# A change to a kernel

A Trainium2 kernel in raw Bass. Each change is traced through the code before it is run; then its result is given, and at the end why.

## The inputs

The reference program's inputs, by name, type and shape:

~~~text
x: float32 [4, 512, 256]
cond_1024: float32 [4, 256]
L0_cond_Wc: float32 [256, 1536]
L0_cond_bc: float32 [1536]
L0_cond_Wq: float32 [256, 256]
L0_cond_bq: float32 [256]
L0_cond_Wk: float32 [256, 256]
L0_cond_bk: float32 [256]
L0_cond_Wv: float32 [256, 256]
L0_cond_bv: float32 [256]
L0_cond_Wo: float32 [256, 256]
L0_cond_bo: float32 [256]
L0_cond_W1: float32 [256, 1024]
L0_cond_b1: float32 [1024]
L0_cond_W2: float32 [1024, 256]
L0_cond_b2: float32 [256]
L1_cond_Wm: float32 [256, 1536]
L1_cond_bm: float32 [1536]
L1_cond_Lam_re: float32 [64]
L1_cond_Lam_im: float32 [64]
L1_cond_B_re: float32 [64, 256]
L1_cond_B_im: float32 [64, 256]
L1_cond_C_re: float32 [256, 64]
L1_cond_C_im: float32 [256, 64]
L1_cond_D_diag: float32 [256]
L1_cond_log_step: float32 [64]
L1_cond_Wc: float32 [256, 512]
L1_cond_bc: float32 [512]
L1_cond_W1: float32 [256, 1024]
L1_cond_b1: float32 [1024]
L1_cond_W2: float32 [1024, 256]
L1_cond_b2: float32 [256]
L2_cond_norm1_g: float32 [256]
L2_cond_norm1_b: float32 [256]
L2_cond_Wq: float32 [256, 256]
L2_cond_Wk: float32 [256, 256]
L2_cond_Wv: float32 [256, 256]
L2_cond_Wo: float32 [256, 256]
L2_cond_norm2_g: float32 [256]
L2_cond_norm2_b: float32 [256]
L2_cond_W1: float32 [256, 1024]
L2_cond_W2: float32 [1024, 256]
L2_cond_ada_W: float32 [256, 1536]
L2_cond_ada_b: float32 [1536]
L3_cond_ln_g: float32 [256]
L3_cond_ln_b: float32 [256]
L3_cond_W1: float32 [256, 256]
L3_cond_b1: float32 [256]
L3_cond_W2: float32 [256, 8192]
L3_cond_b2: float32 [8192]
~~~

## The kernel

This version passes the check below. Parts that the changes do not touch are left out, as marked.

~~~python
from contextlib import ExitStack
import concourse.bass as bass
from concourse import mybir
F32 = mybir.dt.float32
BF16 = mybir.dt.bfloat16
I32 = mybir.dt.int32
ACT = mybir.ActivationFunctionType
ALU = mybir.AluOpType
AX = mybir.AxisListType
P = 128
B, T, D = 4, 512, 256
TT = T // P
DH = D // P
NH, HD = 16, 16
F = 1024
FM = F // P
# ... lines 17 to 29 left out
NG = 16
NSTEP = NG * 16
# ... lines 32 to 35 left out
def attention_schedule(rope):
    s = {}
    def put(n, *task):
        s.setdefault(n, []).append(task)
    for b in range(B):
# ... lines 41 to 46 left out
        for half in range(2):
            q, k = (-56 + 6 * half, -54 + 6 * half) if first else ((o - 12, o - 5), (o + 8, o + 14))[half]
            for at, c in ((q, "Q"), (k, "K")):
                put(at, c, b, half)
                if rope:
                    put(at + (0 if first else 4 if at == o - 12 else 3), "R" + c, b, half)
                put(at + (1 if first else 5), "S" + c, b, half)
                put(at + (1 if first else 20), "W" + c, b, half)
        for g in range(4):
            put((-52, -52, -46, -8)[g] if first else o + (18, 35, 50, 66)[g], "FILL", b, g)
        put(64 * b + 1, "V", b, 0)
# ... lines 58 to 63 stand in the diff
        put(16 * G + 18, "O", G, 0)
        put(16 * G + 19, "OSAVE", G, 0)
        put(16 * G + 23, "OLOAD", G, 0)
        if G % 2:
            put(16 * G + 27, "RCP", G // 2, 0)
            put(16 * G + 28, "RSAVE", G // 2, 0)
# ... lines 70 to 74 left out
def build(nc, A, out):
    misc = {}
    scheds = [attention_schedule(False), attention_schedule(True)]
    for a, sched in enumerate(scheds):
        for n in sorted(sched):
            for task in sched[n]:
                if task[0] in MISC_KINDS:
                    misc[(a,) + task] = sum(1 for k in misc if k[0] == a)
# ... lines 83 to 88 stand in the diff
            return nc.dram_tensor(name, shape, dt, kind="Internal").ap()
# ... lines 90 to 96 stand in the diff
        bias_bc = sb("bias_bc", [P, 4, D])
        ident = sb("ident", [P, P])
        rot = sb("rot", [P, P])
        rope = sb("rope", [P, 2, T])
        rows = sb("rows", [NROWS, P])
        col = sb("col", [P, NROWS])
# ... lines 103 to 107 left out
        mbias = sb("mbias", [96, 512])
        mcol = sb("mcol", [P, 2, 4, 96])
        mod = sb("mod", [P, 6, 2, 2, B])
        st6 = sb("st6", [P, TT, 6])
        mv = sb("mv", [P, TT, 2])
        ve = sb("ve", [P, TT])
# ... lines 114 to 124 stand in the diff
            ap = U[:, at[0]:at[0] + words]
            at[0] += words
            assert at[0] <= UW, at[0]
            return ap if dt == F32 else ap.bitcast(dt)
        QP = [take(1024, BF16).rearrange("p (j t) -> p j t", j=4) for _ in range(4)]
        KP = [take(1024, BF16).rearrange("p (j t) -> p j t", j=4) for _ in range(4)]
# ... lines 131 to 142 left out
        at[0] = 0
# ... lines 144 to 153 left out
        s5B = take(512).rearrange("p (a n) -> p a n", a=2)
        s5C = take(512).rearrange("p (a k n) -> p a k n", a=2, k=2)
        s5W = take(512).rearrange("p (a n) -> p a n", a=2)
        s5t = take(512).rearrange("p (a n) -> p a n", a=2)
        Wm0 = PH[:, :, :, :].rearrange("p a b t -> p (a b t)")[:, 0:3072].rearrange("p (k n) -> p k n", k=2)
        at[0] = 0
# ... lines 160 to 172 stand in the diff
        c4 = sb("c4", [B, D])
        c4s = sb("c4s", [B, 8])
        lnc = sb("lnc", [P, 2, 32])
        h3 = sb("h3", [P, 2, 32])
        b2row = [U[:, 8192 + 1024 * r:8192 + 1024 * (r + 1)] for r in range(2)]
        wrow = [U[:, 10240 + 1024 * r:10240 + 1024 * (r + 1)] for r in range(2)]
        modf = sb("modf", [P, 2, 2, B])
        czero, czero2 = sb("czero", [P, 1]), sb("czero2", [P, 1])
# ... lines 181 to 192 left out
        ld_mlp = [sem(f"ld_mlp{i}") for i in range(3)]
# ... lines 194 to 209 left out
        ln_stats, ln_rstd, ln_done = sem("ln_stats"), sem("ln_rstd"), sem("ln_done")
        class Chain:
            def __init__(self, eng, s):
                self.eng, self.s, self.n = eng, s, 0
# ... lines 214 to 217 left out
        def column(name, i):
            return col[:, ROWS[name][0] + i:ROWS[name][0] + i + 1]
        def batch(b):
            return x[:, TT * b:TT * (b + 1), :]
        def bank(i, n=512):
            return PS[:, i, 0:n]
        def tiles(part):
            return range(TT) if part is None else range(2 * part, 2 * part + 2)
        def norm_stats(v, link, k, b, waits, part=None):
# ... lines 227 to 237 left out
        def norm_rstd(pool, link, k):
            pool.wait_ge(ln_stats, k + 1)
            link(pool.tensor_tensor(rs[:, 0, :], ve[:, :], mhalf[:, :], ALU.pow))
            link(pool.tensor_tensor(rs[:, 1, :], rs[:, 0, :], rs[:, 0, :], ALU.mult))
            link(pool.tensor_tensor(rs[:, 1, :], rs[:, 1, :], ve[:, :], ALU.mult))
            link(pool.tensor_scalar(rs[:, 1, :], rs[:, 1, :], -0.5, 1.5, ALU.mult, ALU.add))
            pool.tensor_tensor(rs[:, 2, :], rs[:, 0, :], rs[:, 1, :], ALU.mult).then_inc(ln_rstd, 1)
        def norm_apply(v, k, b, waits, part=None):
# ... lines 246 to 251 left out
            if part != 0:
                ins.then_inc(ln_done, 1)
        def turn(pe, dst, half, src=None):
            for t in range(TT):
                s_ = xnorm[:, t, half * P:(half + 1) * P] if src is None else src(t)
# ... lines 257 to 291 left out
        def save_gates(sp, i):
            l = MOD_L[i]
            sp.wait_ge(mod_row, i + 1)
            sp.dma_start(d_gate[l, 0], mrow_f[32:32 + B, 0:D]).then_inc(gate_saved, 16)
            sp.dma_start(d_gate[l, 1], mrow_f[64:64 + B, D:2 * D]).then_inc(gate_saved, 16)
# ... lines 297 to 306 left out
        class Attention:
            def __init__(self, a, before):
                self.a, self.before, self.sched = a, before, scheds[a]
                n = f"a{a}_"
                self.st_full, self.st_read = sem(n + "st_full"), sem(n + "st_read")
                self.sm_full, self.sm_free = sem(n + "sm_full"), sem(n + "sm_free")
                self.pv_done, self.o_free = sem(n + "pv_done"), sem(n + "o_free")
                self.m_full, self.m_free = sem(n + "misc_full"), sem(n + "misc_free")
                self.split = [sem(n + f"split{i}") for i in range(2)]
                (self.saved, self.filled, self.mset, self.osaved, self.oloaded, self.sloaded, self.rsaved,
                 self.rloaded) = moved
                self.b0 = B * a
                self.rec, self.y = sem(n + "rec"), sem(n + "y")
                self.mlp = None
                self.xd = sem(n + "x_done")
                self.init = sem(n + "init")
                self.norm0 = 0 if a == 0 else 16
# ... lines 324 to 332 left out
            def lead(self):
                return self.tasks(-100, LEAD)
            def tail(self):
                return self.tasks(TAIL + 1, 1000)
            def pe_task(self, pe):
                def misc_done(ins):
                    ins.then_inc(self.m_full, 1)
                def task(kind, b, i):
# ... lines 341 to 379 left out
            def pe(self, pe):
                for s, n in self.before:
                    pe.wait_ge(s, n)
                for n in self.steps(self.pe_task(pe)):
# ... lines 384 to 404 left out
                    if n % 4 == 1 and 0 <= (n - 5) // 4 < NG * 4:
                        m = (n - 5) // 4
                        b, g, kt = m // 16, m // 4 % 4, m % 4
                        pe.wait_ge(self.st_read, 4 * m + 4)
# ... lines 409 to 416 left out
            def act_task(self, act):
                def task(kind, b, i):
                    if kind == "T":
# ... lines 420 to 425 left out
                        nc.scalar.activation(XN[:, b % 2, i, :], bank(7), ACT.Identity, bias=mod[:, m, 0, i, b:b + 1],
                                             scale=mod[:, m, 1, i, b:b + 1]).then_inc(self.m_free, 1)
                    elif kind in ("Q", "K"):
# ... lines 429 to 432 left out
                        if self.a == 0:
                            bias = bq16[:, i:i + 1] if kind == "Q" else column("L0_bk", i)
                            ins = nc.scalar.activation(o, bank(7), ACT.Identity, bias=bias,
                                                       scale=1.0 / HD if kind == "Q" else 1.0)
# ... lines 437 to 439 left out
                    elif kind == "V" and self.a == 1:
# ... lines 441 to 443 left out
                        nc.scalar.activation(Vt[:, 2 * i:2 * i + 2, :, 0:HD],
                                             bank(7).rearrange("p (t h c) -> p t h c", t=2, h=NH),
                                             ACT.Copy).then_inc(self.m_free, 1)
                    elif kind == "O":
# ... lines 448 to 450 left out
                        nc.scalar.activation(Osb[b % 2], bank(6), ACT.Copy).then_inc(self.o_free, 1)
                return task
            def act(self, act):
                for n in self.steps(self.act_task(act)):
                    if 0 <= n < NSTEP:
                        m, j = n // 4, n % 4
                        act.wait_ge(self.st_full, n + 1)
                        if j == 0 and m >= 2:
                            act.wait_ge(self.pv_done, m - 1)
                        nc.scalar.activation(PH[:, m % 2, j, :], bank(n % 2), ACT.Exp).then_inc(self.st_read, 1)
            def split_part(self, eng, link, kind, b, i, rest):
# ... lines 462 to 475 left out
                eng.tensor_tensor(d[:, 2, :], rest, d[:, 1, :], ALU.subtract).then_inc(self.split[i], 1)
            def dve_task(self, v, link):
                def task(kind, b, i):
# ... lines 479 to 500 left out
                    elif kind in ("RQ", "RK"):
# ... lines 502 to 505 left out
                        v.tensor_tensor(rt[k], bank(7), rope[:, 1, :], ALU.mult).then_inc(self.m_free, 1)
# ... lines 507 to 515 left out
                    elif kind == "NORM":
                        v.wait_ge(self.oloaded[b % 2], 32 * (self.b0 + b // 2 + 1))
                        v.wait_ge(self.rloaded[b % 2], 16 * (self.b0 + b // 2 + 1))
                        if b >= 2:
                            v.wait_ge(self.m_full, self.idx("PJ", b // 2 - 1, 1) + 1)
# ... lines 521 to 524 left out
                    elif kind == "PJ":
# ... lines 526 to 528 left out
                        if b:
                            v.wait_ge(self.xd, 2 * b + i - 1)
                        if b == B - 1:
                            v.wait_ge(self.mlp.xd, 1)
# ... lines 533 to 550 left out
                        v.tensor_reduce(mx[:, G % 2, c:c + 2], PS[:, 2 + (w - 1) % 4:4 + (w - 1) % 4, :],
                                        AX.X, ALU.max).then_inc(self.sm_free, 1)
            def pool_task(self, pool, link):
                def task(kind, b, i):
                    if kind == "LNS":
                        if i:
# ... lines 557 to 562 stand in the diff
                        if self.a == 0 and i == 0:
                            pool.wait_ge(ld_gate[0], 16)
                            pool.wait_ge(ln_done, self.norm0 + b + 1)
                            link(pool.tensor_tensor(gate_bias[:, :], gates[:, 0, 0, b, :], bias_bc[:, 1, :], ALU.mult))
                            for t in range(TT):
                                ins = pool.tensor_tensor(x[:, TT * b + t, :], x[:, TT * b + t, :], gate_bias[:, :], ALU.add)
                            link(ins)
                        pool.wait_ge(self.m_free, self.idx(kind, b, i) + 1)
                        xs = x[:, TT * b + 2 * i:TT * b + 2 * i + 2, :]
                        pool.tensor_tensor(xs, xs, tsc[:, 2 * i:2 * i + 2, :], ALU.add).then_inc(self.xd, 1)
                return task
            def pool(self, pool, link):
                for n in self.steps(self.pool_task(pool, link)):
                    pass
            def sync_task(self, sp):
                def task(kind, b, i):
# ... lines 579 to 582 left out
                    elif kind == "FILL":
                        g = i
                        sp.wait_ge(self.saved[g // 2], 32 * (self.b0 + b + 1))
                        if b:
                            sp.wait_ge(self.st_full, 64 * (b - 1) + 16 * (g + 1))
                        q = d_parts[self.a, 4 * b + 2 * (g // 2)]
                        k = d_parts[self.a, 4 * b + 2 * (g // 2) + 1]
                        for dst, src, plan in ((QP[g], q, ("000", "11", "2")), (KP[g], k, ("012", "01", "0"))):
                            slot = 0
                            for pieces in plan:
                                for c in pieces:
                                    s_ = src[64 * (g % 2):64 * (g % 2) + 64, int(c), :].rearrange(
                                        "(j d) t -> d j t", j=4)
                                    sp.dma_start(dst[16 * slot:16 * slot + 16, :, :], s_).then_inc(self.filled[g], 16)
# ... lines 597 to 620 left out
                    elif kind == "RLOAD":
                        sp.wait_ge(self.rsaved[b % 2], 16 * (self.b0 + b // 2 + 1))
                        sp.dma_start(Oden[b % 2], d_rec[self.a, b].unsqueeze(1).to_broadcast([8, HD, T])).then_inc(
                            self.rloaded[b % 2], 16)
                return task
        def share(lead, slot):
            return lead[len(lead) * slot // (2 * FM):len(lead) * (slot + 1) // (2 * FM)]
        class MLP:
            def __init__(self, l, before, xready, norm0, b1, func, bias_row, after, t_free):
                self.l, self.before, self.xready, self.norm0 = l, before, xready, norm0
                self.b1, self.func, self.bias_row, self.after, self.t_free = b1, func, bias_row, after, t_free
                n = f"m{l}_"
# ... lines 633 to 638 stand in the diff
                pe.wait_ge(ln_done, self.norm0 + b + 1)
                for s_, n in self.t_free(b):
                    pe.wait_ge(s_, n)
                if b:
                    pe.wait_ge(self.t_out, 2 * b)
                for half in range(2):
                    turn(pe, self.t_bank(b, half), half).then_inc(self.t_full, 1)
            def pe(self, pe, fill, lead):
                for s_, n in self.before:
                    pe.wait_ge(s_, n)
                if self.l != 1:
                    self.pe_transposes(pe, 0)
                pe.wait_ge(ld_mlp[self.l], 32)
                for b in range(B):
                    pe.wait_ge(self.t_out, 2 * b + 2)
                    for m in range(FM):
                        q = FM * b + m
                        if q >= 2:
                            pe.wait_ge(self.h_free, q - 1)
# ... lines 658 to 660 left out
                        ins.then_inc(self.h_full, 1)
# ... lines 662 to 668 left out
                    if b:
                        pe.wait_ge(self.acc_free, b)
                    else:
                        pe.wait_ge(self.t_out, 2)
                    for m in range(FM):
# ... lines 674 to 676 left out
                        pe.wait_ge(self.h_free, FM * b + m + 1)
# ... lines 678 to 680 left out
                    ins.then_inc(self.w2, 1)
                    if b + 1 < B:
                        fill(0, b)
            def act(self, act, fill, lead):
                for b in range(B):
                    for m in range(FM):
                        act.wait_ge(self.h_full, FM * b + m + 1)
                        if m == 0 and b:
                            act.wait_ge(self.w2, b)
                        bias = column(self.b1, m) if self.b1 else 0.0
                        nc.scalar.activation(H[:, m, :], bank(4 + (FM * b + m) % 2), self.func,
                                             bias=bias).then_inc(self.h_free, 1)
                        if b == B - 1:
                            for task in share(lead, m):
                                task()
                    fill(b)
                for m in range(FM):
                    for task in share(lead, FM + m):
                        task()
            def dve_norm(self, v, link, b):
                s_, n = self.xready
                norm_stats(v, link, self.norm0 + b, b, [(s_, n * (b + 1))])
                norm_apply(v, self.norm0 + b, b, [(self.t_full, 2 * b)] if b else
                           [(s5.t_full, 2 * B)] if self.l == 1 else [])
            def dve_modulate(self, v, b):
                if b >= 2:
                    v.wait_ge(self.h_full, FM * (b - 1))
                m = 2 * self.l + 1
                for half in range(2):
                    v.wait_ge(self.t_full, 2 * b + half + 1)
                    v.tensor_scalar(XN[:, b % 2, half, :], self.t_bank(b, half), mod[:, m, 1, half, b:b + 1],
                                    mod[:, m, 0, half, b:b + 1], ALU.mult, ALU.add).then_inc(self.t_out, 1)
            def dve(self, v, link, side, fill, lead):
                if self.l != 1:
                    self.dve_modulate(v, 0)
                for b in range(B):
# ... lines 717 to 720 left out
                    if b + 1 < B:
# ... lines 722 to 726 left out
                        if b == 0 and self.l != 1:
                            for t in self.after.tail():
                                if t[0] == "NORM":
                                    self.after.dve_task(v, link)(*t)
                        side(b)
# ... lines 732 to 738 stand in the diff
                        v.wait_ge(self.after.xd, B if self.l == 1 else 2 * (B - 1))
                    if b == 1 and self.l != 1:
                        v.wait_ge(self.after.xd, 2 * B)
                    v.tensor_tensor(tsc[:, :, :], PS[:, 0:TT, 0:D],
                                    gates[:, self.l % 2, 1, b:b + 1, :].to_broadcast([P, TT, D]),
                                    ALU.mult).then_inc(self.acc_free, 1)
# ... lines 745 to 748 left out
            def pool(self, pool, link, fill, lead):
                for b in range(B):
                    if b + 1 < B:
                        norm_rstd(pool, link, self.norm0 + b + 1)
                        fill(b)
                    else:
                        for task in lead:
                            task()
                    if self.bias_row is not None:
                        link(pool.tensor_tensor(gate_bias[:, :], gates[:, self.l % 2, 1, b, :],
                                                bias_bc[:, self.bias_row, :], ALU.mult))
                        pool.wait_ge(ln_done, self.norm0 + b + 1)
                        for t in range(TT):
                            ins = pool.tensor_tensor(x[:, TT * b + t, :], x[:, TT * b + t, :], gate_bias[:, :], ALU.add)
                        link(ins)
                    pool.wait_ge(self.acc_free, b + 1)
                    pool.tensor_tensor(batch(b), batch(b), tsc[:, :, :], ALU.add).then_inc(self.xd, 1)
                    if b == 0 and self.l != 1:
# ... lines 767 to 772 stand in the diff
                self.t_full, self.t_out = sem("s_t_full"), sem("s_t_out")
                self.bu_full, self.bu_free = sem("s_bu_full"), sem("s_bu_free")
                self.scan, self.yprod = sem("s_scan"), sem("s_yprod")
                self.c_full, self.acc_free, self.xd = sem("s_c_full"), sem("s_acc_free"), sem("s_x_done")
            def pe(self, pe):
                for s_, n in self.before:
                    pe.wait_ge(s_, n)
                def inputs(b):
                    pe.wait_ge(self.t_out, 2 * b + 2)
# ... lines 782 to 788 left out
                def outputs(b):
                    pe.wait_ge(self.yprod, b + 1)
                    if b:
                        pe.wait_ge(self.acc_free, b)
# ... lines 793 to 810 left out
            def pe_transposes(self, pe, b):
                pe.wait_ge(ln_done, self.norm0 + b + 1)
                if b:
                    pe.wait_ge(self.t_out, 2 * b)
                for half in range(2):
                    turn(pe, bank(6 + half), half).then_inc(self.t_full, 1)
            def dve_norm(self, v, link, b):
                    s_, n = self.xready
                    norm_stats(v, link, self.norm0 + b, b, [(s_, n * (b + 1))])
                    norm_apply(v, self.norm0 + b, b, [(self.t_full, 2 * b)] if b else [(mlp0.t_full, 2 * B)])
                    self.dve_modulate(v, b)
            def dve_modulate(self, v, b):
                    if b >= 3:
                        v.wait_ge(self.c_full, b - 2)
                    for half in range(2):
                        v.wait_ge(self.t_full, 2 * b + half + 1)
                        v.tensor_scalar(XS[b % 3][:, half, :], bank(6 + half), mod[:, 2, 1, half, b:b + 1],
                                        mod[:, 2, 0, half, b:b + 1], ALU.mult, ALU.add).then_inc(self.t_out, 1)
            def dve(self, v, link):
                def result(b):
                    v.wait_ge(self.c_full, b + 1)
                    if b == 0:
                        v.wait_ge(ld_gate[1], 16)
                        v.wait_ge(mlp0.xd, B)
                    else:
                        v.wait_ge(self.xd, b)
                    v.tensor_tensor(tsc[:, :, :], PS[:, 0:TT, 0:D],
                                    gates[:, 1, 0, b:b + 1, :].to_broadcast([P, TT, D]),
                                    ALU.mult).then_inc(self.acc_free, 1)
                for b in range(B):
# ... lines 841 to 848 left out
                    v.tensor_tensor(bu[1], bank(5), SS, ALU.mult).then_inc(self.bu_free, 1)
# ... lines 850 to 865 left out
            def pool(self, pool, link):
                def add(b):
                    pool.wait_ge(self.acc_free, b + 1)
                    pool.tensor_tensor(batch(b), batch(b), tsc[:, :, :], ALU.add).then_inc(self.xd, 1)
                for b in range(B):
                    if b + 2 < B:
                        norm_rstd(pool, link, self.norm0 + b + 2)
                    elif b + 2 == B:
                        norm_rstd(pool, link, mlp1.norm0)
                    pool.wait_ge(self.scan, b + 1)
                    if b >= 2:
                        pool.wait_ge(self.c_full, b - 1)
                    pool.tensor_tensor(ysc[b % 2][0], yst[b % 2], CC, ALU.mult)
                    pool.tensor_tensor(ysc[b % 2][1], yst[b % 2], SS, ALU.mult).then_inc(self.yprod, 1)
                    if b:
                        add(b - 1)
                add(B - 1)
# ... lines 883 to 1013 left out
        def mod_simple(v, link, i, m, s_shift, s_scale, g=None, b_=None):
# ... lines 1015 to 1029 left out
        def fill0_pe(pe, slot, b):
            i, W, C, nchunk = SETS[b]
            if slot < 2 and b == 0:
                tail_pe(pe, att0, mlp0, slot)
            if slot == 0:
                pe.wait_ge(mlp0.t_out, 2 * b + 4)
                mod_rows(pe, i, W, C, nchunk, [(ld_mid, 16 * 4)])
            elif slot == 2:
                if b == 0:
                    pe.wait_ge(att0.m_free, PJ0)
                mod_turn(pe, i, nchunk)
# ... lines 1041 to 1059 left out
        def s5_matrices_pe(pe):
            pe.wait_ge(s5_pre, 1)
            pe.wait_ge(mlp0.h_free, FM * B)
            for a in range(2):
                for k in range(DH):
                    pe.transpose(PS[:, 4, (2 * a + k) * P:(2 * a + k + 1) * P], s5W[:, a, k * P:(k + 1) * P], ident[:, :])
                    ins = pe.transpose(PS[:, 5, (2 * a + k) * P:(2 * a + k + 1) * P], s5C[:, a, k, :], ident[:, :])
            ins.then_inc(s5_tr, 1)
        def s5_matrices_dve(v):
            v.wait_ge(s5_tr, 1)
            v.tensor_copy(BT, bank(4).rearrange("p (a k n) -> p a k n", a=2, k=2))
            v.tensor_scalar(CT[:, 0, :], PS[:, 5, 0:D], c_(M2SG), None, ALU.mult)
            v.tensor_scalar(CT[:, 1, :], PS[:, 5, D:2 * D], -2.0, None, ALU.mult).then_inc(s5_ready, 1)
# ... lines 1073 to 1083 left out
        def fill1_pe(pe, slot, b):
            pe.wait_ge(mlp1.t_out, 2 * b + 4)
# ... lines 1086 to 1101 left out
        def fill1_act(act, b):
            if b == 1:
                for m in range(2):
                    act.wait_ge(l3_h, 1)
                    nc.scalar.activation(h3[:, m, 0:B], PS[:, 7, m * 32:m * 32 + B], ACT.Gelu,
                                         bias=column("L3_b1", m)).then_inc(l3_hg, 1)
        def cond_norm(v, link):
# ... lines 1109 to 1112 left out
            v.tensor_scalar(c4[:, :], c4[:, :], c4s[:, 6:7], c4s[:, 1:2], ALU.subtract, ALU.mult).then_inc(l3_ready, 1)
# ... lines 1114 to 1133 left out
        def nothing(*_):
# ... lines 1135 to 1138 left out
        class Low:
            def __init__(self, before, xready):
                self.before, self.xready = before, xready
            def pe(self, pe):
                for s_, n in self.before:
                    pe.wait_ge(s_, n)
# ... lines 1145 to 1152 left out
                for b in range(B):
# ... lines 1154 to 1156 left out
                    for half in range(2):
                        turn(pe, bank(6 + half), half,
                             lambda t: x[:, TT * b + t, half * P:(half + 1) * P]).then_inc(f_t, 1)
# ... lines 1160 to 1195 left out
            def act(self, act):
                for b in range(B):
                    for h in range(DH):
                        q = 2 * b + h
                        act.wait_ge(f_y, q + 1)
                        nc.scalar.activation(gT[b][:, h, :], bank(q % 4), ACT.Gelu).then_inc(f_yo, 1)
            def dve(self, v, link):
# ... lines 1203 to 1207 left out
                for b in range(B):
                    for half in range(2):
                        v.wait_ge(f_t, 2 * b + half + 1)
                        v.tensor_copy(xT[b][:, half, :], bank(6 + half)).then_inc(f_to, 1)
# ... lines 1212 to 1217 left out
                for b in range(B):
                    v.wait_ge(f_o, b + 1)
                    v.tensor_tensor(batch(b), batch(b), PS[:, 0:TT, 0:D], ALU.add).then_inc(f_oo, 1)
            def sync(self, sp):
                for b in range(B):
                    sp.wait_ge(f_oo, b + 1)
                    sp.dma_start(out[b].rearrange("(t p) d -> p t d", p=P), batch(b)).then_inc(out_done, 16)
# ... lines 1225 to 1238 stand in the diff
        att0.mlp, att1.mlp = mlp0, mlp2
        def calls(task, tasks):
            return [lambda t=t: task(*t) for t in tasks]
        block = ctx.enter_context(nc.Block())
        @block.tensor
        def _(pe):
            setup_pe(pe)
            for t in att0.lead():
                att0.pe_task(pe)(*t)
            att0.pe(pe)
            def s5_first():
                pe.wait_ge(mod_ready, 4)
# ... lines 1251 to 1257 stand in the diff
                pe.wait_ge(mlp1.t_out, 2 * B)
            mlp1.pe(pe, lambda slot, b: fill1_pe(pe, slot, b),
                    [att1_first] + calls(att1.pe_task(pe), att1.lead()))
            att1.pe(pe)
            mlp2.pe(pe, lambda slot, b: tail_pe(pe, att1, mlp2, slot) if slot < 2 and b == 0 else None, [])
            low.pe(pe)
        @block.scalar
        def _(act):
            act.dma_start(ident[:, :], A["const_ident"]).then_inc(ld_const, 16)
            act.dma_start(batch(0), A["x"][0].rearrange("(t p) d -> p t d", p=P)).then_inc(ld_x[0], 16)
# ... lines 1268 to 1270 left out
            for k, name in enumerate(("L0_cond_bv", "L0_cond_bo", "L0_cond_b2", "L1_cond_b2")):
                act.dma_start(bias_bc[:, k, :], A[name].partition_broadcast(P)).then_inc(ld_bias, 16)
# ... lines 1273 to 1285 left out
        def _(v):
            link = Chain(v, dve_c)
            setup_dve(v, link)
            lead = att0.lead()
# ... lines 1290 to 1294 left out
            mod_simple(v, link, 0, 1, SHIFT2, SCALE2)
            v.tensor_copy(czero2[:, :], czero[:, :]).then_inc(mods_set, 1)
            setup_columns(v, link)
            for t in lead[4:]:
                att0.dve_task(v, link)(*t)
            att0.dve(v, link)
# ... lines 1301 to 1308 stand in the diff
                att1.set_ones(v, link)
            mlp1.dve(v, link, lambda b: cond_norm(v, link) if b == 0 else None,
                     lambda b: fill1_dve(v, link, b), calls(att1.dve_task(v, link), att1.lead()[:4]) +
                     [att1_ones] + calls(att1.dve_task(v, link), att1.lead()[4:]))
            att1.dve(v, link)
            mlp2.dve(v, link, nothing, nothing, [])
            low.dve(v, link)
        @block.gpsimd
        def _(pool):
            link = Chain(pool, pool_c)
            att0.set_ones(pool, link)
            pool.wait_ge(att0.init, 1)
# ... lines 1321 to 1332 left out
        def _(sp):
# ... lines 1334 to 1343 left out
            for b in range(1, B):
                sp.dma_start(batch(b), A["x"][b].rearrange("(t p) d -> p t d", p=P)).then_inc(ld_x[b], 16)
            save_gates(sp, 0)
            load_gates(sp, 0)
            lead = [t for t in att0.tasks(-100, 1000)]
            for t in lead[:len(att0.lead())]:
                att0.sync_task(sp)(*t)
            sp.dma_start(W1[:, :, :], view(A["L0_cond_W1"])).then_inc(ld_mlp[0], 16)
            sp.dma_start(W2[:, :, :], view(A["L0_cond_W2"])).then_inc(ld_mlp[0], 16)
# ... lines 1353 to 1364 left out
            sp.wait_ge(att0.pv_done, 4 * NG)
# ... lines 1366 to 1369 left out
            sp.wait_ge(att0.m_free, PJ0)
# ... lines 1371 to 1377 left out
                                         ld_bc, 16)
            for k, name in enumerate(("L2_cond_Wq", "L2_cond_Wk", "L2_cond_Wv", "L2_cond_Wo")):
                sp.dma_start(WA[:, k], view(A[name])).then_inc(ld_wa, 16)
            save_gates(sp, 1)
            load_mbias(sp, A["L1_cond_bc"], 1)
            load_gates(sp, 1)
# ... lines 1384 to 1390 stand in the diff
            load_gates(sp, 2)
            w3, b3 = view(A["L3_cond_W2"]), A["L3_cond_b2"]
            def load_ring(r):
                for j in range(4):
                    c = slice(2048 * j + 1024 * r, 2048 * j + 1024 * (r + 1))
                    sp.dma_start(ring[j], w3[:, :, c]).then_inc(ld_ring[r], 16)
                    sp.dma_start(b2row[r][32 * j:32 * j + 32, :], b3[c].partition_broadcast(32)).then_inc(ld_b2[r], 16)
            sp.wait_ge(mlp1.t_full, 2)
            sp.wait_ge(s5.c_full, B)
# ... lines 1400 to 1408 left out
            for j in range(4):
                sp.dma_start(raw_a1[:, j], d_low[j].rearrange("b (h d r) -> d b h r", h=DH, r=RANK)).then_inc(ld_low, 16)
            lead = [t for t in att1.tasks(-100, 1000)]
            for t in lead[:len(att1.lead())]:
                att1.sync_task(sp)(*t)
            sp.wait_ge(mlp1.w2, B)
            sp.dma_start(W1[:, :, :], view(A["L2_cond_W1"])).then_inc(ld_mlp[2], 16)
            sp.dma_start(W2[:, :, :], view(A["L2_cond_W2"])).then_inc(ld_mlp[2], 16)
# ... lines 1417 to 1432 left out
def kernel(**inputs):
# ... lines 1434 to 1438 left out
    arrays, args = {}, {}
    for name, value in list(inputs.items()) + list(constants().items()):
        a = _np.ascontiguousarray(value)
        arrays[f"in_{name}_dram"] = a
        args[name] = nc.dram_tensor(f"in_{name}_dram", a.shape, _mybir.dt.from_np(a.dtype), kind="ExternalInput").ap()
# ... lines 1444 to 1447 left out
~~~

## The check

Each version is built for the chip and then run in the instruction-level simulator with its race detector on. The run must end, and the outputs must be finite and agree with the reference within bounds. A version can fail by a data race, a semaphore race, a deadlock, NaN or inf, wrong values, a read of memory that it has not written, or a refusal by the build. The simulator fills memory that was never written with NaN and refuses most reads of bytes that still belong to an earlier tile.

## Change 1, to the kernel above

~~~diff
--- before.py
+++ after.py
@@ -58,6 +58,7 @@
         put(64 * b + 4, "V", b, 1)
         put(64 * b + 91, "PJ", b, 0)
         put(64 * b + 94, "PJ", b, 1)
+        put(226 + 6 * b, "W1S", b, 0)
     for G in range(NG):
         put(16 * G - 10, "M", G, 0)
         put(16 * G - 9, "MROW", G, 0)
@@ -83,6 +84,9 @@
     with ExitStack() as ctx:
         def sb(name, shape, dt=F32):
             return ctx.enter_context(nc.sbuf_tensor(name, shape, dt))
+        def alias(name, shape):
+            with nc.sbuf_tensor(name, shape, mybir.dt.float32r) as t:
+                return t
         def sem(name):
             return ctx.enter_context(nc.semaphore(name))
         def scratch(name, shape, dt=F32):
@@ -90,7 +94,9 @@
         PS = ctx.enter_context(nc.psum_tensor("PS", [P, 8, 512], F32))
         x = sb("x", [P, B * TT, D])
         WA = sb("WA", [P, 4, DH, D])
+        W1R = alias("W1R", [P, DH, F])
         W1 = sb("W1", [P, DH, F])
+        W2R = alias("W2R", [P, FM, D])
         W2 = sb("W2", [P, FM, D])
         gates = sb("gates", [P, 2, 2, B, D])
         gate_bias = sb("gate_bias", [P, D])
@@ -114,11 +120,14 @@
         rs = sb("rs", [P, 3, TT])
         mhalf = sb("mhalf", [P, TT])
         xnorm = sb("xnorm", [P, TT, D])
+        XNR = alias("XNR", [P, 2, DH, T])
         XN = sb("XN", [P, 2, DH, T])
         tsc = sb("tsc", [P, 4, D])
+        PHR = alias("PHR", [P, 2, 4, T])
         PH = sb("PH", [P, 2, 4, T])
         H = PH[:, :, :, :].rearrange("p a b t -> p (a b) t")
         UW = 21504
+        UR = alias("UR", [P, UW])
         U = sb("U", [P, UW])
         at = [0]
         def take(words, dt=F32):
@@ -160,13 +169,19 @@
         bu = [take(T) for _ in range(2)]
         ysc = [[take(T) for _ in range(2)] for _ in range(2)]
         yst = [take(T) for _ in range(2)]
-        XS = [take(2 * T).rearrange("p (h t) -> p h t", h=2) for _ in range(3)]
+        XS2 = take(2 * T)
+        at[0] = 6144
+        XS = [t.rearrange("p (h t) -> p h t", h=2) for t in (take(2 * T), take(2 * T), XS2)]
         at[0] = 0
         xT = [take(2 * T).rearrange("p (h t) -> p h t", h=2) for _ in range(B)]
         gT = [take(2 * T).rearrange("p (h t) -> p h t", h=2) for _ in range(B)]
         z1 = [take(T) for _ in range(B)]
         z2 = [take(T) for _ in range(B)]
         btr = take(2 * B * D).rearrange("p (a b d) -> p a b d", a=2, b=B)
+        W1h = UR[:, 0:2048].rearrange("p (k n) -> p k n", k=DH)
+        W2h = UR[:, 2048:4096].rearrange("p (m n) -> p m n", m=FM)
+        XH = UR[:, 4096:6144].rearrange("p (a k t) -> p a k t", a=2, k=DH)
+        HH = PHR[:, 1]
         sv = sb("sv", [P, 64])
         lam = sb("lam", [P, 4])
         lam_i = sb("lam_i", [P, 1], I32)
@@ -557,6 +572,15 @@
                             norm_rstd(pool, link, self.norm0 + b)
                     elif kind == "MLS":
                         norm_rstd(pool, link, self.mlp.norm0)
+                    elif kind == "W1S":
+                        if b == 0:
+                            pool.wait_ge(ld_mlp[self.mlp.l], 32)
+                            pool.wait_ge(self.st_full, NSTEP - 32)
+                        c = slice(512 * (b % 2), 512 * (b % 2 + 1))
+                        link(pool.tensor_tensor(W1h[:, b // 2, c], W1[:, b // 2, c],
+                                                czero[:, 0:1].to_broadcast([P, 512]), ALU.add))
+                        pool.tensor_tensor(W1R[:, b // 2, c], W1[:, b // 2, c], W1h[:, b // 2, c].bitcast(F32),
+                                           ALU.subtract).then_inc(self.mlp.w_low, 1)
                     elif kind in ("SQ", "SK") and (b, i) != (0, 0):
                         self.split_part(pool, link, kind, b, i, Onum[1] if b == 0 else resid)
                     elif kind == "PJ":
@@ -633,6 +657,7 @@
                 self.t_full, self.t_out = sem(n + "t_full"), sem(n + "t_out")
                 self.h_full, self.h_free = sem(n + "h_full"), sem(n + "h_free")
                 self.w2, self.acc_free, self.xd = sem(n + "w2"), sem(n + "acc_free"), sem(n + "x_done")
+                self.batch_w2 = 1
             def t_bank(self, b, half):
                 return bank((6 if b or self.l == 1 else 2) + half)
             def pe_transposes(self, pe, b):
@@ -732,7 +757,7 @@
                     else:
                         for task in lead:
                             task()
-                    v.wait_ge(self.w2, b + 1)
+                    v.wait_ge(self.w2, self.batch_w2 * (b + 1))
                     if b:
                         v.wait_ge(self.xd, b)
                     if b == 0:
@@ -767,6 +792,126 @@
                         for t in self.after.tail():
                             if t[0] == "PJ":
                                 self.after.pool_task(pool, link)(*t)
+        class SplitMLP(MLP):
+            def __init__(self, *args):
+                super().__init__(*args)
+                n = f"m{self.l}_"
+                self.w_high, self.w_low = sem(n + "w_high"), sem(n + "w_low")
+                self.x_low, self.h_low = sem(n + "x_low"), sem(n + "h_low")
+                self.batch_w2 = FM
+            def pe(self, pe, fill, lead):
+                for s_, n in self.before:
+                    pe.wait_ge(s_, n)
+                self.pe_transposes(pe, 0)
+                pe.wait_ge(self.w_low, 4)
+                def product1(q):
+                    b, m = q // FM, q % FM
+                    if m == 0:
+                        pe.wait_ge(self.x_low, b + 1)
+                    if q >= 2:
+                        pe.wait_ge(self.h_free, q - 1)
+                    c = slice(m * P, (m + 1) * P)
+                    for k in range(DH):
+                        for i, (w, a) in enumerate(((W1h, XH), (W1h, XNR), (W1R, XH))):
+                            ins = pe.matmul(bank(4 + q % 2), w[:, k, c], a[:, b % 2, k, :],
+                                            start=(k == 0 and i == 0), stop=(k == 1 and i == 2))
+                    ins.then_inc(self.h_full, 1)
+                def product2(q):
+                    b, m = q // FM, q % FM
+                    if m == 0 and b:
+                        pe.wait_ge(self.acc_free, b)
+                    if b == 0:
+                        pe.wait_ge(self.t_out, 2)
+                        pe.wait_ge(self.w_low, 5 + m // 2)
+                    pe.wait_ge(self.h_low, q + 1)
+                    for t in range(TT):
+                        c = slice(t * P, (t + 1) * P)
+                        for i, (a, w) in enumerate(((HH, W2h), (HH, W2R), (PHR[:, 0], W2h))):
+                            ins = pe.matmul(bank(t, D), a[:, q % 4, c], w[:, m, :],
+                                            start=(m == 0 and i == 0), stop=(m == FM - 1 and i == 2))
+                    ins.then_inc(self.w2, 1)
+                product1(0)
+                product1(1)
+                for q in range(FM * B):
+                    b, m = q // FM, q % FM
+                    if b and m in (1, 2):
+                        fill(m, b - 1)
+                    if m == 4 and b + 1 < B:
+                        self.pe_transposes(pe, b + 1)
+                    if q + 2 < FM * B:
+                        product1(q + 2)
+                    product2(q)
+                    if b == B - 1:
+                        for task in share(lead, 2 * m) + share(lead, 2 * m + 1):
+                            task()
+                    elif m == FM - 1:
+                        fill(0, b)
+            def act(self, act, fill, lead):
+                for c in range(4):
+                    if c == 0:
+                        act.wait_ge(ld_mlp[self.l], 32)
+                        act.wait_ge(self.after.st_full, NSTEP)
+                    nc.scalar.activation(W2h[:, 2 * c:2 * c + 2, :], W2[:, 2 * c:2 * c + 2, :],
+                                         ACT.Copy).then_inc(self.w_high, 1)
+                for q in range(FM * B):
+                    act.wait_ge(self.h_full, q + 1)
+                    if q >= 4:
+                        act.wait_ge(self.w2, q - 3)
+                    bias = column(self.b1, q % FM) if self.b1 else 0.0
+                    nc.scalar.activation(PH[:, 0, q % 4, :], bank(4 + q % 2), self.func, bias=bias)
+                    nc.scalar.activation(HH[:, q % 4, :], bank(4 + q % 2), self.func, bias=bias).then_inc(self.h_free, 1)
+            def dve_modulate(self, v, b):
+                if b >= 2:
+                    v.wait_ge(self.h_full, FM * (b - 1))
+                m = 2 * self.l + 1
+                for half in range(2):
+                    v.wait_ge(self.t_full, 2 * b + half + 1)
+                    scale, shift = mod[:, m, 1, half, b:b + 1], mod[:, m, 0, half, b:b + 1]
+                    v.tensor_scalar(XN[:, b % 2, half, :], self.t_bank(b, half), scale, shift, ALU.mult, ALU.add)
+                    v.tensor_scalar(XH[:, b % 2, half, :], self.t_bank(b, half), scale, shift, ALU.mult,
+                                    ALU.add).then_inc(self.t_out, 1)
+                v.wait_ge(self.t_out, 2 * b + 2)
+                v.tensor_tensor(XNR[:, b % 2], XN[:, b % 2], XH[:, b % 2].bitcast(F32), ALU.subtract).then_inc(self.x_low, 1)
+            def pool(self, pool, link, fill, lead):
+                def w2_low(c):
+                    pool.wait_ge(self.w_high, c + 1)
+                    pool.tensor_tensor(W2R[:, 2 * c:2 * c + 2, :], W2[:, 2 * c:2 * c + 2, :],
+                                       W2h[:, 2 * c:2 * c + 2, :].bitcast(F32), ALU.subtract).then_inc(self.w_low, 1)
+                def tail(i):
+                    for t in self.after.tail():
+                        if t[0] == "PJ" and t[2] == i:
+                            self.after.pool_task(pool, link)(*t)
+                def add(b):
+                    pool.wait_ge(self.acc_free, b + 1)
+                    pool.tensor_tensor(batch(b), batch(b), tsc[:, :, :], ALU.add).then_inc(self.xd, 1)
+                w2_low(0)
+                for q in range(FM * B):
+                    b, m = q // FM, q % FM
+                    pool.wait_ge(self.h_free, q + 1)
+                    pool.tensor_tensor(PHR[:, 0, q % 4, :], PH[:, 0, q % 4, :], HH[:, q % 4, :].bitcast(F32),
+                                       ALU.subtract).then_inc(self.h_low, 1)
+                    if q < 3:
+                        w2_low(q + 1)
+                    if m == 2:
+                        if b + 1 < B:
+                            norm_rstd(pool, link, self.norm0 + b + 1)
+                            fill(b)
+                        else:
+                            lead[0]() if lead else None
+                    elif m == 1 and b:
+                        add(b - 1)
+                    elif m in (3, 5) and b == 1:
+                        tail(m // 4)
+                    elif m == 4 and b == B - 1:
+                        lead[1]() if lead else None
+                    if m == 6 and self.bias_row is not None:
+                        link(pool.tensor_tensor(gate_bias[:, :], gates[:, self.l % 2, 1, b, :],
+                                                bias_bc[:, self.bias_row, :], ALU.mult))
+                        pool.wait_ge(ln_done, self.norm0 + b + 1)
+                        for t in range(TT):
+                            ins = pool.tensor_tensor(x[:, TT * b + t, :], x[:, TT * b + t, :], gate_bias[:, :], ALU.add)
+                        link(ins)
+                add(B - 1)
         class S5:
             def __init__(self, before, xready, norm0):
                 self.before, self.xready, self.norm0 = before, xready, norm0
@@ -1225,14 +1370,14 @@
                 sp.wait_ge(out_done, 16 * B)
         PJ0, PJ1 = (len([k for k in misc if k[0] == a]) for a in range(2))
         att0 = Attention(0, [])
-        mlp0 = MLP(0, [(att0.st_read, NSTEP)], (att0.xd, 2), 4, "L0_b1", ACT.Gelu, 2, att0, lambda b: [
+        mlp0 = SplitMLP(0, [(att0.st_read, NSTEP)], (att0.xd, 2), 4, "L0_b1", ACT.Gelu, 2, att0, lambda b: [
             [(att0.sm_free, 8 * NG)], [(att0.o_free, NG), (att0.m_free, att0.idx("PJ", B - 1, 0))],
             [(att0.m_free, PJ0), (mod_ready, 2)], [(mod_ready, 3)]][b])
         s5 = S5([(s5_ready, 1), (mlp0.acc_free, B)], (mlp0.xd, 1), 8)
         mlp1 = MLP(1, [(s5.acc_free, B), (s5.bu_free, B)], (s5.xd, 1), 12, "L1_b1", ACT.Gelu_apprx_tanh, 3, s5,
                    lambda b: [[(s5.t_out, 2 * B)], [], [(l3_ready, 2), (l3_hg, 2)], [(l3_wr, 1)]][b])
         att1 = Attention(1, [(mlp1.acc_free, B), (mlp1.h_free, FM * B)])
-        mlp2 = MLP(2, [(att1.st_read, NSTEP)], (att1.xd, 2), 20, None, ACT.Gelu, None, att1, lambda b: [
+        mlp2 = SplitMLP(2, [(att1.st_read, NSTEP)], (att1.xd, 2), 20, None, ACT.Gelu, None, att1, lambda b: [
             [(att1.sm_free, 8 * NG)], [(att1.o_free, NG), (att1.m_free, att1.idx("PJ", B - 1, 0))],
             [(att1.m_free, PJ1)], []][b])
         low = Low([(mlp2.t_out, 2 * B), (mlp2.acc_free, B), (mlp2.h_free, FM * B)], (mlp2.xd, 1))
@@ -1251,7 +1396,8 @@
                 s5.pe_transposes(pe, 0)
             def s5_second():
                 s5.pe_transposes(pe, 1)
-            mlp0.pe(pe, lambda slot, b: fill0_pe(pe, slot, b), [nothing, nothing, s5_first, lambda: s5_matrices_pe(pe), s5_second, nothing])
+            mlp0.pe(pe, lambda slot, b: fill0_pe(pe, slot, b), [nothing, nothing, nothing, s5_first, nothing,
+                                                                  s5_second, lambda: s5_matrices_pe(pe), nothing])
             s5.pe(pe)
             def att1_first():
                 pe.wait_ge(l3_wr, 2)
@@ -1301,8 +1447,8 @@
             def s5_side(b):
                 (s5_decay, s5_angles, s5_tables)[b](v, link)
             mlp0.dve(v, link, s5_side, lambda b: fill0_dve(v, link, b),
-                     [lambda: s5.dve_norm(v, link, 0), lambda: s5_matrices_dve(v),
-                      lambda: s5.dve_norm(v, link, 1)])
+                     [lambda: s5.dve_norm(v, link, 0), lambda: s5.dve_norm(v, link, 1),
+                      lambda: s5_matrices_dve(v)])
             s5.dve(v, link)
             def att1_ones():
                 v.wait_ge(low_saved, 128)
@@ -1384,7 +1530,7 @@
             sp.wait_ge(mod_row, 3)
             load_mbias(sp, A["L2_cond_ada_b"], 3)
             save_gates(sp, 3)
-            sp.wait_ge(mlp0.w2, B)
+            sp.wait_ge(mlp0.w2, FM * B)
             sp.dma_start(W1[:, :, :], view(A["L1_cond_W1"])).then_inc(ld_mlp[1], 16)
             sp.dma_start(W2[:, :, :], view(A["L1_cond_W2"])).then_inc(ld_mlp[1], 16)
             sp.wait_ge(mlp0.xd, B)
~~~

### Trace

1. Hunks in order.
   - Schedule: four "W1S" tasks at steps 226, 232, 238, 244.
   - `alias`: float32r tensors W1R, W2R, XNR, PHR, UR, each entered and left just before the F32 tensor of the same shape.
   - U: XS is moved. W1h is at words 0:2048, W2h 2048:4096, XH 4096:6144. HH is `PHR[:, 1]`.
   - Pool: the W1S split. `batch_w2` scales the w2 wait.
   - New class SplitMLP, with semaphores w_high, w_low, x_low, h_low. mlp0 and mlp2 use it.
   - PE lead becomes eight entries, DVE lead is reordered, and SP waits `mlp0.w2` to FM*B = 32.

2. Aliases. `with nc.sbuf_tensor(...) as t: return t` frees the space, and the next `sb` has the same byte size, so W1R lies on W1, XNR on XN, PHR on PH and UR on U. No SBUF is added. Matmul operands W1h, W1R, XH, XNR, HH, `PHR[:, 0]`, W2h and W2R are all written through float32r names by ACT, DVE or Pool into SBUF. Outputs are 512 or 256 fp32, within one bank.

3. Do W1h, W2h and XH overwrite live attention operands? QP takes words 0:4096 and KP 4096:8192. W1h covers QP[0] and QP[1], last read by batch 3 groups 0 and 1, steps 192 to 223. W1S waits `st_full` for 256-32 = 224, which closes it. W2h covers QP[2] and QP[3], and ACT waits `st_full` NSTEP. XH covers KP[0] and KP[1]; DVE writes it after t_full, whose transposes follow all attention matmuls on PE, and the Trainium skill's TensorE page has matmuls start and complete in program order.

4. W1S by hand. b=0: row 0 columns 0:512; b=1: row 0 512:1024; b=2 and 3: row 1. The first write is linked, then W1R gets W1 minus W1h in place. w_low reaches 4, and `pe.wait_ge(self.w_low, 4)` covers all four. The first task waits `ld_mlp` 32 on the same queue. `czero` is written in left-out setup code.

5. W2. ACT chunk c raises w_high to c+1, and Pool writes W2R chunk c and raises w_low to 5+c. Product 2 waits `5 + m // 2`: m=0 needs 5, m=7 needs 8. Pool does chunks 1, 2, 3 after q=0, 1, 2. PE needs chunk 1 at q=2, so there is no cycle. The later reload of W1 and W2 waits w2 32, the last product.

6. H ring, four slots. At q=0 ACT writes PH[0,0] and HH[0]; h_free becomes 1 on the second write. ACT's queue is strict FIFO, as the skill's PSUM page says, and the increment sits on the later activation. Pool subtracts in place and h_low becomes 1; PE product 2 then reads both. At q=4 ACT waits w2 >= 1, which frees slot 0; at q=31 it waits 28. Bank 4+q%2 is rewritten by product1(q) only after h_free q-1. These orders hold.

7. Does the two-step lookahead of product 1 deadlock? At q=6 PE issues product1(8), needing x_low 2. Transposes of batch 1 are issued at q=4 and need ln_done. Pool's norm_rstd is at q=2, after h_low 3. DVE must run modulate(1) before its wait for w2 8. That call is left out (717-720 or 722-726, or 745-748). Lines 745-748 are just enough for the PJ tail loop that mirrors Pool's four-line one, so modulate probably precedes the wait, though the printed lines do not prove it.

8. Batch 1 with the tail. At q=8 product 2 waits acc_free 1, given by DVE after w2 8. Pool q=9 posts h_low 10, then add(0) raises mlp xd to 1. DVE's PJ(3,*) waits for that. PE at q=10 waits `m_free` PJ0: PJ(3,1) needs only att xd 6 and the slot 1 matmuls of q=9. Pool q=11 and 13 run `tail(3//4)`=0 and `tail(5//4)`=1, so att xd is 8. DVE needs 8 only after w2 16. No cycle shows.

9. Batch 3. s5_first runs at q=27, after fills at q=23 and 26 give mod_ready 4. Pool lead[0] is at q=26 and lead[1] at q=28, each after its h_low. s5_second is at q=29. s5_matrices at q=30 waits h_free 32: product1(31) was issued at q=29 and ACT 31 needs w2 28, so banks 4 and 5 are free. The DVE order norm 0, norm 1, matrices matches PE's. DVE's w2 32 wait follows.

10. Other buffers. XH and XNR slot b%2 are rewritten for b=2 after h_full 8, the last read of batch 0. The gate bias at m==6 waits ln_done and precedes add(b). Transposes of batches 2 and 3 into banks 6 and 7 wait mod_ready 2 and 3.

11. XS. After `at[0] = 0`, bu, ysc and yst end at 4096, so XS[2] is 4096:5120, XS[0] 6144:7168 and XS[1] 7168:8192. The first two, written during batch 3, miss XH; XS[2] is written after mlp0. Do the s5 or mid-mod buffers (lines 144-153, loads 1366-1369) lie below word 8192? Those lines are left out. A load below 6144 during mlp0 would race; nothing printed shows one.

12. ACT of SplitMLP drops fill and lead. The printed mlp0 work for ACT names none, and the call itself is left out.

13. Forecast: the printed waits order every new access. The riskiest is W1h over QP[0] and QP[1], closed by `pool.wait_ge(self.st_full, NSTEP - 32)`. The remaining risk is the unseen U layout, a race, then the unseen modulate place, a deadlock. A pass is expected.

Verdict before the run: it passes the check (chance of passing: 69 in 100).

### Result

The version passed the check.

## Why change 1 passed

A near version failed with a semaphore race:

~~~text
SemaphoreRace: Activation (I-6018) increments semaphore 207:m0_w_high from 4 to 5 and is not ordered after Pool (I-9334)'s wait for it >= 1, which can be met by Pool (I-9332) (incremented it to 1) and also by this update: on hardware the wait may pass after either.
~~~

From that version to this one:

~~~diff
--- before.py
+++ after.py
@@ -578,7 +578,6 @@
                             pool.wait_ge(self.st_full, NSTEP - 32)
                         c = slice(512 * (b % 2), 512 * (b % 2 + 1))
-                        pool.tensor_tensor(W1h[:, b // 2, c], W1[:, b // 2, c], czero[:, 0:1].to_broadcast([P, 512]),
-                                           ALU.add).then_inc(self.mlp.w_high, 1)
-                        pool.wait_ge(self.mlp.w_high, b + 1)
+                        link(pool.tensor_tensor(W1h[:, b // 2, c], W1[:, b // 2, c],
+                                                czero[:, 0:1].to_broadcast([P, 512]), ALU.add))
                         pool.tensor_tensor(W1R[:, b // 2, c], W1[:, b // 2, c], W1h[:, b // 2, c].bitcast(F32),
                                            ALU.subtract).then_inc(self.mlp.w_low, 1)
@@ -838,5 +837,5 @@
                     if b and m in (1, 2):
                         fill(m, b - 1)
-                    if m == 3 and b + 1 < B:
+                    if m == 4 and b + 1 < B:
                         self.pe_transposes(pe, b + 1)
                     if q + 2 < FM * B:
@@ -876,5 +875,5 @@
             def pool(self, pool, link, fill, lead):
                 def w2_low(c):
-                    pool.wait_ge(self.w_high, 5 + c)
+                    pool.wait_ge(self.w_high, c + 1)
                     pool.tensor_tensor(W2R[:, 2 * c:2 * c + 2, :], W2[:, 2 * c:2 * c + 2, :],
                                        W2h[:, 2 * c:2 * c + 2, :].bitcast(F32), ALU.subtract).then_inc(self.w_low, 1)
@@ -894,5 +893,5 @@
                     if q < 3:
                         w2_low(q + 1)
-                    if m == 0:
+                    if m == 2:
                         if b + 1 < B:
                             norm_rstd(pool, link, self.norm0 + b + 1)
~~~

The place that could most easily have broken is `w_high`. In the near version two engines raised it. Pool's four W1h writes carried `then_inc(self.mlp.w_high, 1)` and Pool waited `b + 1`. Activation's four W2h copies raised the same semaphore, and Pool waited `5 + c`.

Activation waits only `ld_mlp`, `after.st_full` and its own queue. None of these follows Pool's waits or the increments they count, so a count of 1 could come from either engine. That is the message: Activation I-6018, 4 to 5, is not ordered after Pool I-9334's wait for >= 1, which Pool I-9332 was meant to meet.

Here the W1h write is ordered by `link(...)` on Pool's own chain. `w_high` has one incrementer, the activation ending `.then_inc(self.w_high, 1)`, and `pool.wait_ge(self.w_high, c + 1)` runs from 1 to 4. `w_low` is raised by Pool alone: four times from W1S, then four times in `w2_low`. PE waits for 4, then 5 to 8.

The rule behind the message, for a >= wait as here: an increment that could also meet the wait must be ordered after that wait or after the increments that the wait counted. Chain's body is left out.

The trace in hindsight. The forecast was right. Steps 4 and 5 hold the deciding lines: the W1h write "is linked", and ACT raises w_high to c+1 for Pool's w2_low. Neither asks whether a second engine increments w_high, and step 13 names the W1h overlay as riskiest, so the nearest danger was followed but not named.

One clause of step 3 is too wide. It says the transposes follow all attention matmuls on PE, while `fill0_pe` calls `tail_pe(pe, att0, mlp0, slot)` after batch 0's transposes, and step 8 itself counts on that later attention work. The overlay of XH needs only the matmuls that read KP to come first.

Step 7's place for modulate is a guess from the size of left-out lines; mod_ready 4 in step 9, the U layout and loads in step 11, and the ACT call in step 12 rest on left-out lines. The pass settles the deadlock doubt in step 7 and the overlay race doubt in step 11 for the simulator; a chip run is not run.

To carry over. When a change adds a second stage of work that signals readiness, list every engine that increments each new semaphore; if two unordered engines do, a wait on a low count can be met by the wrong one, so give each its own semaphore or chain.
